# A change to a kernel

A Trainium2 kernel in raw Bass. Each change is traced through the code before it is run; then its result is given, and at the end why.

## The inputs

From the reference program:

~~~python
kernel_name = 'mk_metaformer_d1_conv_nchw128_b10ce7'
~~~

The reference program's inputs, by name, type and shape:

~~~text
x: float32 [2, 128, 64, 64]
L0_conv_b1_offw: float32 [2, 128, 1, 1]
L0_conv_b1_offb: float32 [2]
L0_conv_b1_modw: float32 [1, 128, 1, 1]
L0_conv_b1_modb: float32 [1]
L0_conv_b1_regw: float32 [256, 128, 1, 1]
L0_conv_b1_gng: float32 [256]
L0_conv_b1_gnb: float32 [256]
L0_conv_b2_offw: float32 [2, 128, 1, 1]
L0_conv_b2_offb: float32 [2]
L0_conv_b2_modw: float32 [1, 128, 1, 1]
L0_conv_b2_modb: float32 [1]
L0_conv_b2_regw: float32 [256, 128, 1, 1]
L0_conv_b2_gng: float32 [256]
L0_conv_b2_gnb: float32 [256]
L0_conv_b3_offw: float32 [18, 128, 3, 3]
L0_conv_b3_offb: float32 [18]
L0_conv_b3_modw: float32 [9, 128, 3, 3]
L0_conv_b3_modb: float32 [9]
L0_conv_b3_regw: float32 [256, 128, 3, 3]
L0_conv_b3_gng: float32 [256]
L0_conv_b3_gnb: float32 [256]
L0_conv_b4_offw: float32 [98, 128, 7, 7]
L0_conv_b4_offb: float32 [98]
L0_conv_b4_modw: float32 [49, 128, 7, 7]
L0_conv_b4_modb: float32 [49]
L0_conv_b4_regw: float32 [256, 128, 7, 7]
L0_conv_b4_gng: float32 [256]
L0_conv_b4_gnb: float32 [256]
L0_conv_pool_w: float32 [256, 128, 1, 1]
L0_conv_pool_gng: float32 [256]
L0_conv_pool_gnb: float32 [256]
L0_conv_fuse_w: float32 [128, 1280, 1, 1]
L0_conv_fuse_gng: float32 [128]
L0_conv_fuse_gnb: float32 [128]
L0_ffn_sigma: float32 [16]
L0_ffn_phi: float32 [4096, 16]
L0_ffn_M_u: float32 [4, 3, 128, 128]
L0_ffn_M_phi_plus: float32 [4, 16, 128, 128]
L0_ffn_M_phi_minus: float32 [4, 16, 128, 128]
L0_ffn_log_weights: float32 [4]
L0_ffn_gumbel: float32 [4]
~~~

## The kernel

This version passes the check below. Parts that the changes do not touch are left out, as marked.

~~~python
import concourse.bass as bass
from concourse import mybir
from contextlib import ExitStack
B, C, H, W = 2, 128, 64, 64
HW = H * W
O = 256
TAPS = 49 + 9 + 1 + 1
BRANCHES = ((0, 49), (49, 1), (50, 1), (51, 9))
NBR = len(BRANCHES)
PAD = 3
HP = H + 2 * PAD
TS = H + 3
# ... lines 13 to 19 stand in the diff
HALF = HW // 2
SEG = 4
S = 16
NB = HALF // S
NF = NB
# ... lines 25 to 37 left out
class Steps:
    def __init__(self, eng, sem, base=0):
        self.eng, self.sem, self.base, self.n = eng, sem, base, 0
    def then(self, ins):
        self.n += 1
        ins.then_inc(self.sem, 1)
        self.eng.wait_ge(self.sem, self.base + self.n)
def flat(ap):
    n = len(ap.shape) - 1
    names = " ".join("abcdef"[:n])
    return ap.rearrange(f"p {names} -> p ({names})")
def stage_normalise(nc, x, tables, ident, eps6, xpart, xn, w_om, wom):
    ctx = ExitStack()
    with ctx:
        sb = lambda name, shape, dt=F32: ctx.enter_context(nc.sbuf_tensor(name, shape, dt))
        sem = lambda name: ctx.enter_context(nc.semaphore(name))
        BANKS = 4
        xg = [sb(f"xg{i}", [C, CH]) for i in range(GI)]
        xt = [sb(f"xt{i}", [128, 4, C]) for i in range(GI)]
        stats = sb("ln_stats", [128, GI, 4, 6])
        mv = sb("ln_mv", [128, GI, 4, 2])
        sd = sb("ln_sd", [128, GI, 4])
        rs = sb("ln_rs", [128, GI, 4])
        zero = sb("zero", [TS, 2 * 4 * C])
        xnpad = sb("xnpad", [C, HP, HP])
# ... lines 63 to 67 left out
        x_loaded = [sem(f"x_loaded{i}") for i in range(GI)]
# ... lines 69 to 73 left out
        xn_turned = sem("xn_turned")
        xn_copied = sem("xn_copied")
        summed = sem("x_summed")
        table_written = sem("table_written")
        wom_loaded = sem("wom_loaded")
        xn_stored = sem("xn_stored")
        grid = tables[0].rearrange("(y x) s -> y x s", x=TS)
        work = ExitStack()
        block = work.enter_context(nc.Block())
        def write_table(q, i, half):
            src = xt[i][64 * half:64 * half + 64, :, :]
            for slot, (dy, dx) in enumerate(((0, 0), (0, 1), (1, 0), (1, 1))):
                y0 = 8 * i + half + 2 - dy
                dst = grid[y0:y0 + 7:2, 2 - dx:2 - dx + W, slot * C:(slot + 1) * C]
                q.dma_start(dst.rearrange("t x c -> x t c"), src).then_inc(table_written, 16)
        @block.gpsimd
        def _(pool):
            pool.memset(zero[:], 0.0).then_inc(zero_set, 1)
            pool.memset(xnpad[:], 0.0).then_inc(pad_zeroed, 1)
        @block.sync
        def _(sp):
# ... lines 95 to 101 left out
            sp.dma_start(wom[:], w_om).then_inc(wom_loaded, 16)
            sp.wait_ge(border_written, 64)
            for i in range(GI):
                sp.wait_ge(xn_ready, i + 1)
                write_table(sp, i, 0)
                sp.wait_ge(xn_copied, i + 1)
                lo = 0 if i == 0 else 8 * i + PAD
                hi = HP if i == GI - 1 else 8 * i + PAD + 8
                sp.dma_start(xn[0][:, lo:hi, :], xnpad[:, lo:hi, :]).then_inc(xn_stored, 16)
            sp.wait_ge(table_written, 16 * 8 * GI)
            sp.wait_ge(xn_stored, 16 * GI)
            sp.wait_ge(wom_loaded, 16)
        @block.tensor
        def _(pe):
# ... lines 116 to 124 left out
            for i in range(GI):
                pe.wait_ge(xn_ready, i + 1)
                if i >= BANKS:
                    pe.wait_ge(xn_copied, i - BANKS + 1)
                for j in range(4):
                    last = nc.tensor.transpose(ps_n[i % BANKS][:, 128 * j:128 * j + 128], xt[i][:, j, :], ident[:, :])
                last.then_inc(xn_turned, 1)
# ... lines 132 to 134 left out
        def _(dve):
# ... lines 136 to 144 left out
            def total(i):
                dve.wait_ge(xn_copied, i + 1)
                nc.vector.tensor_reduce(xpart[:, 0, i:i + 1], xnpad[:, 8 * i + PAD:8 * i + PAD + 8, PAD:PAD + W],
                                        AX.XY, ALU.add).then_inc(summed, 1)
# ... lines 149 to 160 left out
            for i in range(GI - 2, GI):
                total(i)
            dve.wait_ge(summed, GI)
        @block.scalar
        def _(act):
            for i in range(GI):
                act.dma_start(xg[i][:, :], x[0, :, i * CH:i * CH + CH]).then_inc(x_loaded[i], 16)
            act.wait_ge(pad_zeroed, 1)
            act.wait_ge(border_written, 64)
            def root(i):
                act.wait_ge(var_ready, i + 1)
                nc.scalar.activation(sd[:, i, :], mv[:, i, :, 1], ACT.Sqrt, bias=eps6[:, 0:1]).then_inc(sd_ready, 1)
            root(0)
            for i in range(GI):
                if i + 1 < GI:
                    root(i + 1)
                act.wait_ge(xn_ready, i + 1)
                write_table(act, i, 1)
                act.wait_ge(xn_turned, i + 1)
                nc.scalar.activation(xnpad[:, 8 * i + PAD:8 * i + PAD + 8, PAD:PAD + W],
                                     ps_n[i % BANKS][:, :].rearrange("p (y x) -> p y x", x=W), ACT.Copy)\
                    .then_inc(xn_copied, 1)
        work.close()
        with nc.Block() as clearing:
            @clearing.sync
            def _(sp):
                for s in x_loaded + [zero_set, border_written, pad_zeroed, x_turned, var_ready, sd_ready,
                                     dve_step, xn_ready, xn_turned, xn_copied, summed, table_written, wom_loaded, xn_stored]:
                    sp.sem_clear(s)
def stage_branches(nc, x, xn, tables, wom, base_om, bias_om, row_off, regw, ident, eps6, om_dram, y_dram, ystats, xpart):
    ctx = ExitStack()
    with ctx:
        sb = lambda name, shape, dt=F32: ctx.enter_context(nc.sbuf_tensor(name, shape, dt))
        sem = lambda name: ctx.enter_context(nc.semaphore(name))
# ... lines 195 to 201 stand in the diff
        fl = sb("fl", [128, 2, TAPS])
        gt = sb("gt", [128, 2, TAPS])
        fr = sb("fr", [128, 2, TAPS])
        a = sb("a", [128, 2, TAPS])
        om_next = sb("om_next", [128, 5, TAPS])
# ... lines 207 to 212 stand in the diff
        yb = [sb(f"yb{h}", [128, 2, CH]) for h in range(3)]
        YB = (0, 1, 2, 1)
        xw = sb("xw", [128, CH])
        xnp = sb("xnp", [C, 8, HP])
        stats1 = sb("stats1", [128, 4, 6])
        mv1 = sb("mv1", [128, 4, 2])
        sd1 = sb("sd1", [128, 4])
        rs1 = sb("rs1", [128, 4])
# ... lines 221 to 231 stand in the diff
        sig_ready = sem("sig_ready")
        sig_used = sem("sig_used")
        step = sem("om_step")
# ... lines 235 to 241 stand in the diff
        paired = sem("paired")
        blended = sem("blended")
        turned = sem("turned")
# ... lines 245 to 257 left out
        xn_turned = sem("x1_xn_turned")
        xn_copied = sem("x1_xn_copied")
        xn_summed = sem("x1_xn_summed")
        xn_stored = sem("x1_xn_stored")
        table_written = sem("x1_table_written")
# ... lines 263 to 269 stand in the diff
        block = ctx.enter_context(nc.Block())
# ... lines 271 to 289 stand in the diff
            return om[0][:, m, c, :] if c < 2 else omw[0][:, 3 * m + c - 2, :]
        @block.sync
# ... lines 292 to 303 stand in the diff
                    .then_inc(spilled, 16)
            def load_om(g):
                sp.wait_ge(spilled, 16 * (4 * g + 4 - AHEAD))
                sp.wait_ge(blended, (g - 1) * TAPS + RING)
# ... lines 308 to 315 left out
            def load_x(c):
                sp.wait_ge(table_written, 16 * 8 * c)
                if c:
                    sp.wait_ge(xn_turned, c)
                sp.dma_start(xw[:, :], x[1, :, c * CH:c * CH + CH]).then_inc(x_loaded, 16)
            def write_table(c):
                sp.wait_ge(xn_ready, c + 1)
                for half in range(2):
                    for slot, (dy, dx) in enumerate(((0, 0), (0, 1), (1, 0), (1, 1))):
                        y0 = 8 * c + half + 2 - dy
                        dst = far[y0:y0 + 7:2, 2 - dx:2 - dx + W, slot * C:(slot + 1) * C]
                        sp.dma_start(dst.rearrange("t x c -> x t c"), xt1[64 * half:64 * half + 64, :, :])\
                            .then_inc(table_written, 16)
# ... lines 329 to 337 stand in the diff
                sp.dma_start(far[y:y + 2, :, :].rearrange("y x s -> (y x s)").rearrange("(p n) -> p n", p=TS),
                             zeros[0:TS, :]).then_inc(far_written, 16)
            for c in (0, TS - 2):
                sp.dma_start(far[2:TS - 2, c:c + 2, :].rearrange("y x s -> y (x s)"), zeros[0:TS - 4, :])\
                    .then_inc(far_written, 16)
# ... lines 343 to 365 stand in the diff
                    load_om(om_at[n])
                if k == 55:
                    for br in range(NBR - 1):
# ... lines 369 to 372 left out
                if c is not None:
                    load_x(c)
                if n == X_FIRST:
                    sp.wait_ge(far_written, 64)
                    sp.sem_inc(stored[2], 16)
                c = chunk_at(n, 5)
                if c is not None:
                    write_table(c)
                c = chunk_at(n, 8)
                if c is not None:
                    store_xn(c)
            for h in range(3):
                sp.wait_ge(stored[h], 16 + 16 * YB.count(h) * NG)
        @block.gpsimd
        def _(pool):
            pool.memset(yb[2][0:TS, :, :], 0.0).then_inc(border_zeroed, 1)
            pool.memset(xnp[:], 0.0).then_inc(pad_zeroed, 1)
            def gather(g, k, j):
                pool.indirect_dma_start(G[k % RING][:, j, :], None, tables[g // GI],
                                        bass.IndirectOffsetOnAxis(ap=om[g % 2][:, j, 0, k:k + 1].bitcast(I32), axis=0))\
# ... lines 393 to 397 left out
            for n in range(RING, NT):
                g, k = divmod(n, TAPS)
                if k == 0:
                    pool.wait_ge(om_loaded[g % 2], 32 * ((g + 1) // 2))
                    if g == GI:
                        pool.wait_ge(table_written, 16 * 8 * GI)
# ... lines 404 to 407 left out
        def _(act):
            act.dma_start(base[:], base_om).then_inc(params, 16)
            act.dma_start(P[:], bias_om.rearrange("(a k) t -> a k t", a=1).to_broadcast([128, 3, TAPS]))\
                .then_inc(params, 16)
            act.dma_start(rowt[:], row_off).then_inc(params, 16)
            act.sem_inc(evacuated, 2)
            def sigmoid(m):
                act.wait_ge(mod_ready, m + 1)
                act.wait_ge(sig_used, m + 1)
                nc.scalar.activation(sg[:, :], P[:, 2, :], ACT.Sigmoid).then_inc(sig_ready, 1)
            def corner0(n):
                g, k = divmod(n, TAPS)
                act.wait_ge(gathered[k % RING], (n // RING) * 64 + 64)
                for j in range(4):
                    last = nc.scalar.activation(G[k % RING][:, j, 0:C], G[k % RING][:, j, 0:C], ACT.Copy,
                                                scale=om[g % 2][:, j, 1, k:k + 1])
                last.then_inc(first_corner, 1)
            def copy_out(n):
# ... lines 426 to 428 left out
                nc.scalar.activation(sT[n % 2][:, :], ps_t[n % 2][:, :], ACT.Copy).then_inc(copied, 1)
            def evacuate(g, br):
                act.wait_ge(summed, g * TAPS + ends[br])
                n = YB.count(YB[br])
                act.wait_ge(stored[YB[br]], g * (16 * n) + 16 * (YB[:br].count(YB[br]) + 1))
                act.wait_ge(measured, g * NBR + (2 if br < NBR - 1 else br + 1))
# ... lines 435 to 440 stand in the diff
            def copy_x(c):
                act.wait_ge(xn_turned, c + 1)
                act.wait_ge(xn_stored, 16 * (2 + c))
                if c:
                    act.wait_ge(xn_summed, c)
                nc.scalar.activation(xnp[:, :, PAD:PAD + W], ps_s[:, :, :].rearrange("p j (y x) -> p (j y) x", x=W),
                                     ACT.Copy).then_inc(xn_copied, 1)
            for m in range(AHEAD):
                sigmoid(m)
            for n in range(NT + LAG + 1):
                g, k = divmod(n, TAPS)
                if n < NT:
                    corner0(n)
                if k - LAG in ends[:NBR - 1]:
                    evacuate(g, ends.index(k - LAG))
                if k == LAG and g:
# ... lines 457 to 465 stand in the diff
                c = chunk_at(n, 6)
                if c is not None:
                    copy_x(c)
        @block.vector
        def _(dve):
            dve.sem_inc(blended, RING)
            dve.sem_inc(measured, 2)
            dve.sem_inc(sig_used, 1)
            dve.wait_ge(params, 48)
            nc.vector.tensor_tensor(base[:], base[:], P[:], ALU.add).then_inc(base_ready, 1)
            dve.wait_ge(base_ready, 1)
            ROW_STEPS, WEIGHT_STEPS = 10, 4
            PER = ROW_STEPS + WEIGHT_STEPS
            row = a[:, 0, :]
# ... lines 480 to 486 stand in the diff
                st.then(nc.vector.tensor_scalar(P[:, 0:2, :], P[:, 0:2, :], 0.0, float(H + 2), ALU.max, ALU.min))
                st.then(nc.vector.tensor_copy(pi[:], P[:, 0:2, :]))
                st.then(nc.vector.tensor_copy(fl[:], pi[:]))
                st.then(nc.vector.tensor_tensor(gt[:], fl[:], P[:, 0:2, :], ALU.is_gt))
                st.then(nc.vector.tensor_tensor(fl[:], fl[:], gt[:], ALU.subtract))
                st.then(nc.vector.tensor_tensor(fr[:], P[:, 0:2, :], fl[:], ALU.subtract))
                st.then(nc.vector.scalar_tensor_tensor(row, fl[:, 0, :], float(TS), fl[:, 1, :], ALU.mult, ALU.add))
                if m > AHEAD:
                    dve.wait_ge(spilled, 16 * (m - AHEAD))
                st.then(nc.vector.tensor_copy(plane(m, 0).bitcast(I32), row))
                assert st.n == ROW_STEPS
            def weights(m):
                st = Steps(dve, step, m * PER + ROW_STEPS)
# ... lines 500 to 502 left out
                dve.sem_inc(sig_used, 1)
# ... lines 504 to 510 left out
                dve.sem_inc(offsets_ready, 1)
            def blend(n):
                g, k = divmod(n, TAPS)
                part = lambda lo, hi: G[k % RING][:, :, lo * C:hi * C].rearrange("p j (c d) -> p j c d", c=hi - lo)
                whole = lambda c: G[k % RING][:, :, c * C:(c + 1) * C]
                dve.wait_ge(gathered[k % RING], (n // RING) * 64 + 64)
                nc.vector.scalar_tensor_tensor(part(1, 4), part(1, 4), 1.0,
# ... lines 518 to 522 left out
                nc.vector.scalar_tensor_tensor(part(0, 2), part(2, 4), 1.0, part(0, 2), ALU.mult, ALU.add)\
# ... lines 524 to 526 left out
                nc.vector.scalar_tensor_tensor(acc[n % 3][:, :, :], whole(1), 1.0, whole(0), ALU.mult, ALU.add)\
# ... lines 528 to 533 left out
            ln = Steps(dve, ln_step)
# ... lines 535 to 549 left out
            def total_x(c):
                dve.wait_ge(xn_copied, c + 1)
                nc.vector.tensor_reduce(xpart[:, 1, c:c + 1], xnp[:, :, PAD:PAD + W], AX.XY, ALU.add)\
                    .then_inc(xn_summed, 1)
            for m in range(AHEAD):
                rows(m)
                weights(m)
            for n in range(NT + 5):
# ... lines 558 to 567 stand in the diff
                    for br in range(NBR - 1):
                        measure(g, br)
                if k == 4 and g:
                    measure(g - 1, NBR - 1)
                c = chunk_at(n, 1)
                if c is not None:
                    measure_x(c)
                c = chunk_at(n, 3)
                if c is not None:
                    normalise_x(c)
                c = chunk_at(n, 8)
                if c is not None:
                    total_x(c)
            dve.wait_ge(measured, NBR * NG + 2)
            dve.wait_ge(xn_summed, GI)
        @block.tensor
# ... lines 584 to 605 stand in the diff
                    pe.wait_ge(copied, n - 1)
                for j in range(4):
                    last = nc.tensor.transpose(ps_t[n % 2][:, 128 * j:128 * j + 128], acc[n % 3][:, j, :], ident[:, :])
                last.then_inc(turned, 1)
            def contract(n):
                g, k = divmod(n, TAPS)
# ... lines 612 to 616 left out
                for half in range(2):
                    last = nc.tensor.matmul(ps_y[:, half, :], R[:, k, 128 * half:128 * half + 128],
                                            sT[n % 2][:, :], start=(k == t0), stop=(k == ends[br] - 1))
                last.then_inc(summed, 1)
            def turn_x(c):
                pe.wait_ge(x_loaded, 16 * (c + 1))
                if c:
                    pe.wait_ge(xn_copied, c)
                for j in range(4):
                    last = nc.tensor.transpose(ps_s[:, j, :], xw[:, 128 * j:128 * j + 128], ident[:, :])
                last.then_inc(x_turned, 1)
            def turn_xn(c):
                pe.wait_ge(xn_ready, c + 1)
# ... lines 630 to 639 stand in the diff
                if n >= LAG and ended:
                    contract(n - LAG)
# ... lines 642 to 650 stand in the diff
                c = chunk_at(n, 5)
                if c is not None:
                    turn_xn(c)
            for n in range(NT - LAG, NT):
                contract(n)
def group_affine(dve, act_sem, st, sq, var, sd, a, b, gm, gamma, beta, ready, nc):
    st.then(nc.vector.tensor_tensor(sq, gm[:, 0, :], gm[:, 0, :], ALU.mult))
    st.then(nc.vector.tensor_tensor(var, gm[:, 1, :], sq, ALU.subtract))
    st.then(nc.vector.tensor_scalar(var, var, 0.0, None, ALU.max))
    dve.sem_inc(ready, 1)
    dve.wait_ge(act_sem, 1)
    st.then(nc.vector.reciprocal(sd, sd))
# ... lines 663 to 665 left out
def stage_fuse(nc, gate, y_dram, ystats, xpart, pool_w, fuse_w, gnp, gnf, blk16, blk8, eps5, fu, fa, fb):
    ctx = ExitStack()
    with ctx:
        sb = lambda name, shape, dt=F32: ctx.enter_context(nc.sbuf_tensor(name, shape, dt))
        sem = lambda name: ctx.enter_context(nc.semaphore(name))
# ... lines 671 to 688 left out
        yin = [sb(f"yin{h}", [128, 2 * NBR, CH]) for h in range(YR)]
        fstats = sb("fstats", [C, NG * 6])
# ... lines 691 to 696 left out
        ps_s = ctx.enter_context(nc.psum_tensor("ps_s", [128, 2, 64], F32))
        ps_f = [ctx.enter_context(nc.psum_tensor(f"ps_f{h}", [C, CH], F32)) for h in range(YR)]
        params = sem("f_params")
        step = sem("f_step")
# ... lines 701 to 719 left out
        block = ctx.enter_context(nc.Block())
        view = lambda t: t.rearrange("p (b n) -> p b n", b=B)
        @block.sync
        def _(sp):
            sp.dma_start(pw[:], pool_w).then_inc(params, 16)
            sp.dma_start(fw[:], fuse_w).then_inc(params, 16)
            sp.dma_start(gp[:], gnp).then_inc(params, 16)
            sp.dma_start(gf[:], gnf).then_inc(params, 16)
            with sp.Fori(0, NG // YR) as i:
                for h in range(YR):
                    sp.wait_ge(fused, i * YR + h + 1)
                    sp.dma_start(yin[h][:], y_dram[bass.ds(i * YR + h, 1), :, :, :, :]
                                 .rearrange("g b h p n -> (g p) (b h) n")).then_inc(y_loaded[h], 16)
        @block.tensor
        def _(pe):
            pe.sem_inc(fused, YR)
# ... lines 736 to 758 left out
            nc.tensor.matmul(ps_s[:, 0, 0:2 * B], blk8[:, :], flat(fme[:]), start=True, stop=True).then_inc(fgm_ready, 1)
        @block.scalar
        def _(act):
            act.sem_inc(fu_ready, YR)
# ... lines 763 to 766 left out
            act.sem_inc(gate, 1)
            with act.Fori(0, B) as b:
                with act.Fori(0, GI // YR) as i:
                    k = b * (GI // YR) + i
                    def copy_out(h):
                        act.wait_ge(fused, k * YR + h + 1 + YR)
                        act.sem_inc(gate, 1)
                        nc.scalar.activation(fu[:, bass.ds(b * HW + i * (YR * CH) + h * CH, CH)], ps_f[h][:, :],
                                             ACT.Identity, bias=bias5[:, bass.ds(b, 1)]).then_inc(fu_ready, 1)
                    for h in range(YR):
                        act.wait_ge(y_loaded[h], k * 16 + 16)
                        act.sem_inc(gate, 1)
# ... lines 779 to 789 left out
        def _(dve):
# ... lines 791 to 810 left out
            dve.sem_inc(ab_ready, 1)
# ... lines 812 to 817 left out
            with dve.Fori(0, NG // YR) as i:
                for h in range(YR):
                    dve.wait_ge(fu_ready, i * YR + h + 1 + YR)
                    dve.sem_inc(gate, 1)
                    nc.vector.bn_stats(fstats[:, bass.ds(i * (6 * YR) + h * 6, 6)],
                                       fu[:, bass.ds(i * (YR * CH) + h * CH, CH)]).then_inc(fu_measured, 1)
            dve.wait_ge(fu_measured, NG)
# ... lines 825 to 829 left out
            nc.vector.tensor_tensor(fme[:, 1, :], fme[:, 1, :], fmv[:, :, 1], ALU.add).then_inc(fme_ready, 1)
# ... lines 831 to 834 left out
def stage_sum(nc, gate, x, fu, fa, fb, accum):
    ctx = ExitStack()
    with ctx:
        sb = lambda name, shape, dt=F32: ctx.enter_context(nc.sbuf_tensor(name, shape, dt))
        sem = lambda name: ctx.enter_context(nc.semaphore(name))
        xg = [sb(f"t_xg{h}", [C, CH]) for h in range(2)]
        rb = [sb(f"t_rb{h}", [C, CH]) for h in range(2)]
        pair = lambda name: [sem(f"{name}{h}") for h in range(2)]
# ... lines 843 to 845 left out
        block = ctx.enter_context(nc.Block())
# ... lines 847 to 849 left out
        def _(sp):
            with sp.Fori(0, B) as b:
                with sp.Fori(0, NH) as i:
                    for h in range(2):
                        sp.wait_ge(t_added[h], b * NH + i + 1)
                        sp.dma_start(xg[h][:, :], x[bass.ds(b, 1), :, bass.ds(i * (2 * CH) + h * CH, CH)]
                                     .rearrange("b c n -> (b c) n")).then_inc(x_loaded[h], 16)
        @block.scalar
        def _(act):
            with act.Fori(0, B) as b:
                with act.Fori(0, NH) as i:
                    for h in range(2):
                        act.wait_ge(t_added[h], b * NH + i + 1)
                        act.sem_inc(gate, 1)
                        nc.scalar.activation(rb[h][:, :], fu[:, bass.ds(b * HW + i * (2 * CH) + h * CH, CH)], ACT.Relu,
                                             bias=fb[:, bass.ds(b, 1)], scale=fa[:, bass.ds(b, 1)])\
                            .then_inc(relu_ready[h], 1)
        @block.vector
        def _(dve):
            for h in range(2):
                dve.sem_inc(t_added[h], 1)
            with dve.Fori(0, B) as b:
                with dve.Fori(0, NH) as i:
                    for h in range(2):
                        k = b * NH + i
                        dve.wait_ge(x_loaded[h], k * 16 + 16)
                        dve.wait_ge(relu_ready[h], k + 1)
                        by_block = lambda t: t[:, :].rearrange("c (n s p) -> c p s n", s=S, p=2)
                        nc.vector.tensor_tensor(
                            accum[:, bass.ds(b * 2, 2), :, bass.ds(i * (2 * NC) + h * NC, NC)],
                            by_block(rb[h]), by_block(xg[h]), ALU.add).then_inc(t_added[h], 1)
def stage_tokens(nc, ident, eps5, accum, uT, dft, dft_edge, spec_dram):
    ctx = ExitStack()
    with ctx:
        sb = lambda name, shape, dt=F32: ctx.enter_context(nc.sbuf_tensor(name, shape, dt))
        sem = lambda name: ctx.enter_context(nc.semaphore(name))
# ... lines 886 to 892 left out
        hi = [sb(f"spec_hi{h}", [128, 2, CH], F32R) for h in range(2)]
        lo = [sb(f"spec_lo{h}", [128, 2, CH], F32R) for h in range(2)]
# ... lines 895 to 916 left out
        step = sem("t_step")
        block = ctx.enter_context(nc.Block())
# ... lines 919 to 926 left out
        def _(sp):
            sp.dma_start(fwd[:], dft.rearrange("n (h m) -> n h m", h=2)).then_inc(params, 16)
            sp.dma_start(fwd_edge[:], dft_edge.rearrange("n (h m) -> n h m", h=2)).then_inc(params, 16)
            for n, (b, p, q) in enumerate(chunks):
                sp.wait_ge(lo_ready, n + 1)
                for half in range(2):
                    for h, t, _ in PARTS:
                        sp.dma_start(bins(b, half, h, (S + 1) * p + 4 * q, 4),
                                     t[n % 2][:, half, :].bitcast(F32)).then_inc(spec_stored[n % 2], 16)
                if p == 1 and q == QS - 1:
                    sp.wait_ge(elo_ready, b + 1)
                    for half in range(2):
                        for h, _, t in PARTS:
                            sp.dma_start(bins(b, half, h, S, 1), t[:, b, half, :].bitcast(F32))\
                                .then_inc(edge_stored, 16)
            for h in range(2):
                sp.wait_ge(spec_stored[h], 6 * 16 * (NCH // 2))
            sp.wait_ge(edge_stored, 6 * 16 * B)
        @block.gpsimd
        def _(pool):
            pool.memset(uT[:, :, 0, 0:1], 0.0).then_inc(edge_zeroed, 1)
        @block.scalar
        def _(act):
# ... lines 950 to 952 left out
            def copy_out(n):
# ... lines 954 to 965 left out
                if p == 1 and q == QS - 1:
                    act.wait_ge(edge_done, b + 1)
                    nc.scalar.activation(ehi[:, b, :, :], ps_e[:, :, :], ACT.Copy).then_inc(ehi_ready, 1)
# ... lines 969 to 1052 left out
def stage_mixtures(nc, phi, dft_taps, m_phi, m_u, sigma, logw, gumbel, accum, uT, mh, ml, hot, kern_dram, t_dram):
    ctx = ExitStack()
    with ctx:
        sb = lambda name, shape, dt=F32: ctx.enter_context(nc.sbuf_tensor(name, shape, dt))
        sem = lambda name: ctx.enter_context(nc.semaphore(name))
# ... lines 1058 to 1074 left out
        pair = lambda name: [sem(f"{name}{h}") for h in range(2)]
        params = sem("s_params")
        phi_loaded = sem("phi_loaded")
        step = sem("s_step")
# ... lines 1079 to 1093 left out
        block = ctx.enter_context(nc.Block())
# ... lines 1095 to 1125 left out
        def _(act):
            act.wait_ge(params, 64)
            act.wait_ge(z_ready, 1)
            nc.scalar.activation(ys[:], lw[:], ACT.Exp, bias=sm[:, 1:2]).then_inc(e_ready, 1)
            nc.scalar.activation(sg[:], sg[:], ACT.Sqrt).then_inc(sig_rooted, 1)
            act.wait_ge(sig_rooted, 1)
            nc.scalar.activation(sg[:], sg[:], ACT.Sqrt).then_inc(sig_rooted, 1)
            for n, (q, c) in enumerate(kernels):
                act.wait_ge(k_done, n + 1)
                nc.scalar.activation(khi[:, q, c, :], ps_k[n % 2][:, :], ACT.Copy).then_inc(k_high, 1)
            act.wait_ge(sig_rooted, 2)
            for k in range(KF):
                c, n = divmod(k, KC)
                act.wait_ge(mt_ready, c + 1)
                nc.scalar.activation(mh[:, :, k, :], mt[c % 2][:, :, n, :], ACT.Copy, scale=sg[:, k:k + 1])\
                    .then_inc(m_rounded, 1)
        @block.vector
        def _(dve):
            dve.sem_inc(added, 2)
# ... lines 1145 to 1174 left out
            def add_regions(hi):
                nonlocal n
                while n < hi:
# ... lines 1178 to 1180 left out
                    nc.vector.tensor_tensor(acc, acc, ps_m[n % 2][:, :, :], ALU.add).then_inc(added, 1)
# ... lines 1182 to 1202 left out
        def _(pe):
# ... lines 1204 to 1210 left out
            for n, (b, p, q) in enumerate(regions):
                pe.wait_ge(added, n + 1)
                for lo, hi, seg in SEGMENTS:
                    for lag in range(3):
                        src, shift = (p - lag) % 2, (p - lag) // 2
# ... lines 1216 to 1220 left out
def stage_spectral(nc, gate, spec_dram, kern_dram, y2_dram, mh, ml, ident):
    ctx = ExitStack()
    with ctx:
        sb = lambda name, shape, dt=F32: ctx.enter_context(nc.sbuf_tensor(name, shape, dt))
        sem = lambda name: ctx.enter_context(nc.semaphore(name))
# ... lines 1226 to 1237 left out
        convolved = sem("sp_convolved")
# ... lines 1239 to 1245 left out
        block = ctx.enter_context(nc.Block())
        SRC = ((0, 2), (1, 0))
        QROW = 2 * 2 * S * KF
        y2_tiles = y2_dram.rearrange("(i t f) p r s e -> i t (f p r s) e", t=4, f=2)
        @block.sync
        def _(sp):
            with sp.Fori(0, B) as b:
                with sp.Fori(0, NF // FG) as g:
                    i = b * (NF // FG) + g
                    for c in range(2):
                        for j in range(FG):
                            sp.wait_ge(convolved, i * (2 * SLOTS) + (SLOTS * c + 2 * j + 2))
                            src = bass.AP(tensor=kern_dram.tensor, offset=c * (QROW // 2),
                                          ap=[[3 * 4 * QROW, NF], [KF, S], [2 * QROW, 6], [QROW, 2], [1, S * KF]])
                            sp.dma_start(tt[j][:, :, :].bitcast(F32), src[bass.ds(g * FG + j, 1), :, :, :, :]
                                         .rearrange("f s h r n -> (f s) h r n")).then_inc(t_loaded[j], 16)
        @block.gpsimd
        def _(pool):
            with pool.Fori(0, NI) as i:
                for j in range(FG):
                    pool.wait_ge(convolved, i * (2 * SLOTS) + (2 * j + 2))
                    for lo, s0, n in ((0, 0, 1), (1, S, 2)):
                        src = bass.AP(tensor=spec_dram.tensor, offset=s0 * C,
                                      ap=[[3 * 2 * EX * C, B * NF], [C, S], [EX * C, 6], [1, n * C]])
                        pool.dma_start(ut[j][:, lo:lo + n, :].rearrange("p a d -> p (a d)").bitcast(F32),
                                       src[bass.ds(i * FG + j, 1), :, :, :]
                                       .rearrange("f s h d -> (f s) h d")).then_inc(u_loaded[j], 16)
# ... lines 1273 to 1275 left out
        def _(act):
            def high(i, c, n):
                act.wait_ge(convolved, i * (2 * SLOTS) + (SLOTS * (c + 1) + n + 1))
                if n == 0:
                    act.wait_ge(mixed, i * 2 + (c + 1))
                act.sem_inc(gate, 1)
                nc.scalar.activation(vh[c][:, n, :, :], spread(ps_v[n % BANKS]), ACT.Copy).then_inc(v_high, 1)
            def copy_y(i, q):
                act.wait_ge(mixed, i * 2 + 4)
                act.sem_inc(gate, 1)
                nc.scalar.activation(yo[:, :], ps_y[q][:, :], ACT.Copy).then_inc(y_copied, 1)
            def copy_yt(i):
                act.wait_ge(y_turned, i + 1)
                act.wait_ge(y_stored, i * 16 + 16)
                act.sem_inc(gate, 1)
                nc.scalar.activation(yt[:, :, :], ps_r[:, :, :], ACT.Copy).then_inc(yt_copied, 1)
# ... lines 1292 to 1294 left out
            act.sem_inc(y_copied, 2)
            act.sem_inc(yt_copied, 1)
            act.sem_inc(y_stored, 16)
# ... lines 1298 to 1322 left out
        def _(dve):
            dve.sem_inc(v_low, BANKS)
            with dve.Fori(0, NI) as i:
                for c in range(2):
                    for n in range(SLOTS):
                        dve.wait_ge(v_high, i * (2 * SLOTS) + (SLOTS * c + n + 1))
                        nc.vector.tensor_tensor(vl[c][:, n, :, :], spread(ps_v[n % BANKS]),
                                                vh[c][:, n, :, :].bitcast(F32), ALU.subtract).then_inc(v_low, 1)
        @block.tensor
        def _(pe):
            pe.sem_inc(convolved, SLOTS)
            pe.sem_inc(mixed, 2)
            def convolve(i, c, n):
                j, p = divmod(n, 2)
                if p == 0:
                    if c == 0:
                        pe.wait_ge(u_loaded[j], i * 32 + 32)
                    pe.wait_ge(t_loaded[j], i * 32 + 16 * (c + 1))
                pe.wait_ge(v_low, i * (2 * SLOTS) + (SLOTS * c + n + 1))
                nc.tensor.matmul(ps_v[n % BANKS][:, :], ut[j][:, SRC[c][p], :], tt[j][:, :, :].rearrange("p r n -> p (r n)"),
                                 start=True, stop=True).then_inc(convolved, 1)
# ... lines 1344 to 1377 left out
def stage_output(nc, y2_dram, t_dram, idft, hot, out):
    ctx = ExitStack()
    with ctx:
        sb = lambda name, shape, dt=F32: ctx.enter_context(nc.sbuf_tensor(name, shape, dt))
        sem = lambda name: ctx.enter_context(nc.semaphore(name))
# ... lines 1383 to 1385 left out
        PS = 2 * S // PARTS
# ... lines 1387 to 1392 left out
        step = sem("out_step")
# ... lines 1394 to 1398 left out
        block = ctx.enter_context(nc.Block())
# ... lines 1400 to 1402 left out
        def _(sp):
            sp.dma_start(inv[:], idft).then_inc(inv_loaded, 16)
            for n, (b, c) in enumerate(parts):
                p, s0 = c // PC, PS * (c % PC)
                if n >= PARTS:
                    sp.wait_ge(inverted, n - PARTS + 1)
                for h in range(2):
                    src = y2_dram[b * NF + 64 * h:b * NF + 64 * h + 64, p, :, s0:s0 + PS, :]
                    sp.dma_start(yd[c][:, h, :, :].rearrange("m s e -> m (s e)"),
                                 src.rearrange("f r s e -> f r (s e)")).then_inc(y_loaded[c], 16)
            for b in range(B):
                sp.wait_ge(added, PARTS * (b + 1))
                for half in range(2):
                    sp.dma_start(out[b, :, HW // 2 * half:HW // 2 * (half + 1)],
                                 ob[b][:, HW // 2 * half:HW // 2 * (half + 1)]).then_inc(o_stored, 16)
            sp.wait_ge(o_stored, 16 * 2 * B)
        @block.scalar
        def _(act):
            for n, (b, c) in enumerate(parts):
                p, s0 = c // PC, PS * (c % PC)
                if n >= PARTS:
                    act.wait_ge(added, n - PARTS + 1)
                act.dma_start(acc[c][:, :, :].rearrange("e s n -> e (s n)"),
                              t_dram[:, 2 * b + p, (S - PS - s0) * NB:(S - s0) * NB]).then_inc(acc_loaded[c], 16)
# ... lines 1427 to 1447 left out
        def _(pe):
            pe.wait_ge(inv_ready, 1)
            for n, (b, c) in enumerate(parts):
                pe.wait_ge(y_loaded[c], 32 * (b + 1))
                if n >= 4:
                    pe.wait_ge(added, n - 3)
                for s in range(PS):
                    for h in range(2):
                        last = nc.tensor.matmul(ps_i[n % 4][:, PS - 1 - s, :], yd[c][:, h, s, :], reach[:, h, :],
                                                start=(h == 0 and s % 4 == 0), stop=(h == 1), skip_group_check=True)
                last.then_inc(inverted, 1)
def program(nc, d):
    ctx = ExitStack()
    with ctx:
        sb = lambda name, shape, dt=F32: ctx.enter_context(nc.sbuf_tensor(name, shape, dt))
        tables = [nc.dram_tensor(f"table{b}", (TROWS, 4 * C), F32, kind="Internal").ap() for b in range(B)]
        xn = [nc.dram_tensor(f"xn{b}", (C, HP, HP), F32, kind="Internal").ap() for b in range(B)]
        om_dram = nc.dram_tensor("om_dram", (NG, 128, 4, 5, TAPS), F32, kind="Internal").ap()
        spec_dram = nc.dram_tensor("spec_dram", (B * NF, 3, 2, EX, C), F32, kind="Internal").ap()
        kern_dram = nc.dram_tensor("kern_dram", (NF, 3, 4, 2, 2 * S * KF), F32, kind="Internal").ap()
        y2_dram = nc.dram_tensor("y2_dram", (B * NF, 2, 2, S, C), F32, kind="Internal").ap()
        t_dram = nc.dram_tensor("t_dram", (C, 2 * B, HALF), F32, kind="Internal").ap()
        y_dram = nc.dram_tensor("y_dram", (NG, NBR, 2, 128, CH), F32, kind="Internal").ap()
        ident = sb("ident", [128, 128])
# ... lines 1472 to 1483 left out
            def _(sp):
                for t, name in ((ident, "ident"), (blk16, "blk16"), (blk8, "blk8")):
                    sp.dma_start(t[:], d[name]).then_inc(const_loaded, 16)
                sp.wait_ge(const_loaded, 48)
            @block.gpsimd
            def _(pool):
                pool.memset(eps6[:], 1e-6)
                pool.memset(eps5[:], 1e-5)
        with nc.sbuf_tensor("wom", [C, 49, 3, TAPS], F32) as wom:
# ... lines 1493 to 1498 left out
        with nc.sbuf_tensor("accum", [C, 2 * B, S, NB], F32) as accum:
            with nc.sbuf_tensor("uT", [C, 2 * B, S + 1, NB], F32) as uT:
                with nc.sbuf_tensor("fu", [C, B * HW], F32) as fu:
# ... lines 1502 to 1509 left out
def kernel(**inputs):
# ... lines 1511 to 1514 left out
    P = "L0_conv_"
# ... lines 1516 to 1520 left out
    base = np.zeros((128, 3, TAPS), f)
    regw = np.zeros((C, TAPS, O), f)
    p = np.arange(128)
    t0 = 0
    for name, k in (("b4", 7), ("b1", 1), ("b2", 1), ("b3", 3)):
        n, lo = k * k, (7 - k) // 2
# ... lines 1527 to 1531 left out
        ky, kx = np.divmod(np.arange(n), k)
# ... lines 1533 to 1580 left out
~~~

## The check

Each version is built for the chip and then run in the instruction-level simulator with its race detector on. The run must end, and the outputs must be finite and agree with the reference within bounds. A version can fail by a data race, a semaphore race, a deadlock, NaN or inf, wrong values, a read of memory that it has not written, or a refusal by the build. The simulator fills memory that was never written with NaN and refuses most reads of bytes that still belong to an earlier tile.

## Change 1, to the kernel above

~~~diff
--- before.py
+++ after.py
@@ -13,7 +13,9 @@
 TROWS = TS * TS
 CH = 512
 GI = HW // CH
-RR = 10
+HR = CH // W + 2 * PAD
+REST = 3 * TAPS - 128
+WIN_TAP = 35
 NG = B * GI
 RING = 6
 KF = 16
@@ -195,7 +197,9 @@
         pair = lambda name: [sem(f"{name}{h}") for h in range(2)]
         base = sb("base", [128, 3, TAPS])
         rowt = sb("rowt", [128, NG * 4])
-        win = sb("win", [C, 7, RR + 1, W])
+        xr = [sb(f"xr{h}", [C, HR, HP]) for h in range(2)]
+        cT = sb("cT", [128, CH])
+        cT2 = sb("cT2", [REST, CH])
         P = sb("P", [128, 3, TAPS])
         sg = sb("sg", [128, TAPS])
         pi = sb("pi", [128, 2, TAPS], I32)
@@ -207,6 +211,7 @@
         om = [sb(f"om{h}", [128, 4, 2, TAPS]) for h in range(2)]
         omw = [sb(f"omw{h}", [128, 4 * 3, TAPS]) for h in range(2)]
         R = sb("R", [C, TAPS, O])
+        first_win = flat(R[:, WIN_TAP:TAPS, :])[:, 0:7 * HR * W].rearrange("c (k r x) -> c k r x", k=7, r=HR)
         G = [sb(f"G{s}", [128, 4, 4 * C]) for s in range(RING)]
         acc = [sb(f"acc{h}", [128, 4, C]) for h in range(3)]
         sT = [sb(f"sT{h}", [C, CH]) for h in range(2)]
@@ -221,11 +226,16 @@
         xt1 = xw[:, :].rearrange("p (j c) -> p j c", j=4)
         ps_y = ctx.enter_context(nc.psum_tensor("ps_y", [128, 2, CH], F32))
         ps_t = [ctx.enter_context(nc.psum_tensor(f"ps_t{h}", [C, CH], F32)) for h in range(2)]
-        ps_o = [ctx.enter_context(nc.psum_tensor(f"ps_o{h}", [128, 3, 128], F32)) for h in range(2)]
+        ps_c = ctx.enter_context(nc.psum_tensor("ps_c", [128, CH], F32))
+        ps_c2 = ctx.enter_context(nc.psum_tensor("ps_c2", [REST, CH], F32))
+        ps_o = ctx.enter_context(nc.psum_tensor("ps_o", [128, 2, 3 * TAPS], F32))
         ps_s = ctx.enter_context(nc.psum_tensor("ps_side", [128, 4, C], F32))
         params = sem("om_params")
         base_ready = sem("base_ready")
-        rows_loaded = pair("rows_loaded")
+        win_loaded = pair("win_loaded")
+        xr_loaded = pair("xr_loaded")
+        convolved = sem("convolved")
+        cT_copied = sem("cT_copied")
         om_done = sem("om_done")
         om_read = sem("om_read")
         mod_ready = sem("mod_ready")
@@ -235,7 +245,7 @@
         offsets_ready = sem("offsets_ready")
         spilled = sem("om_spilled")
         om_loaded = pair("om_loaded")
-        r_loaded = sem("r_loaded")
+        r_loaded = pair("r_loaded")
         gathered = [sem(f"gathered{s}") for s in range(RING)]
         first_corner = sem("first_corner")
         weighted = sem("weighted")
@@ -263,7 +273,6 @@
         ln_step = sem("x1_step")
         NT = NG * TAPS
         NTILE = NG * 4
-        TILE_STEPS = 11
         AHEAD = 4
         LAG = 2
         X_FIRST, X_STEP = 14, 28
@@ -271,19 +280,32 @@
         ends = [t0 + n for t0, n in BRANCHES]
         centre = 24
         conv_taps = sorted(range(49), key=lambda t: (t != centre, t))
-        PAIRS = HP // 2
         far = tables[1].rearrange("(y x) s -> y x s", x=TS)
         def columns(t):
             ky, kx = divmod(t, 7)
             return TAPS if 2 <= ky <= 4 and 2 <= kx <= 4 else 49
-        def tile_at(n, late):
-            m, i = divmod(n - late, TILE_STEPS)
-            return m + AHEAD if i == 0 and 0 <= m < NTILE - AHEAD else None
+        SPAN = [0, 36] + [52] * (NG - 2)
+        BEGIN = [0, 1] + [44 + 56 * i for i in range(NG - 2)]
+        def share_at(n):
+            for gr in range(1, NG):
+                i = n - BEGIN[gr]
+                if 0 <= i < SPAN[gr]:
+                    return gr, 49 * i // SPAN[gr], 49 * (i + 1) // SPAN[gr]
+            return None
+        def group_at(n, late):
+            for gr in range(1, NG):
+                if n == BEGIN[gr] + SPAN[gr] + late:
+                    return gr
+            return None
+        def tile_at(n, late, step):
+            for gr in range(1, NG):
+                j, i = divmod(n - BEGIN[gr] - SPAN[gr] - late, step)
+                if i == 0 and 0 <= j < 4:
+                    return 4 * gr + j
+            return None
         def chunk_at(n, late):
             c, i = divmod(n - X_FIRST - late, X_STEP)
             return c if i == 0 and 0 <= c < GI else None
-        def rows_count(p):
-            return sum(16 * (2 + (q % 5 == 0)) for q in range(p % 2, p + 1, 2))
         def plane(m, c):
             if m >= AHEAD:
                 return om_next[:, c, :]
@@ -292,12 +314,17 @@
         def _(sp):
             for h in range(2):
                 sp.sem_inc(stored[h], 16)
-            def load_rows(p):
-                b, q = divmod(p, PAIRS)
-                s = 2 * (p % 5)
-                for row, slot in ((0, s), (1, s + 1)) if s else ((0, s), (1, s + 1), (0, RR)):
-                    src = bass.AP(tensor=xn[b].tensor, offset=(2 * q + row) * HP, ap=[[HP * HP, C], [1, 7], [1, W]])
-                    sp.dma_start(win[:, :, slot, :], src).then_inc(rows_loaded[p % 2], 16)
+            def load_win(r):
+                src = bass.AP(tensor=xn[0].tensor, offset=r * HP, ap=[[HP * HP, C], [1, 7], [1, W]])
+                sp.dma_start(first_win[:, :, r, :], src).then_inc(win_loaded[r // 8], 16)
+            def load_xr(gr):
+                b, i = divmod(gr, GI)
+                if gr >= 3:
+                    sp.wait_ge(convolved, gr - 2)
+                if gr == GI:
+                    sp.wait_ge(xn_stored, 16 * (2 + GI))
+                sp.dma_start(flat(xr[gr % 2][:]), xn[b][:, 8 * i:8 * i + HR, :].rearrange("c y x -> c (y x)"))\
+                    .then_inc(xr_loaded[gr % 2], 16)
             def spill(m):
                 sp.wait_ge(offsets_ready, m + 1)
                 sp.dma_start(om_dram[m // 4, :, m % 4, :, :].rearrange("p a t -> p (a t)"), flat(om_next[:]))\
@@ -329,9 +356,11 @@
             def store_xn(c):
                 sp.wait_ge(xn_copied, c + 1)
                 sp.dma_start(xn[1][:, 8 * c + PAD:8 * c + PAD + 8, :], xnp[:, :, :]).then_inc(xn_stored, 16)
-            for p in range(5):
-                load_rows(p)
-            sp.dma_start(R[:], regw).then_inc(r_loaded, 16)
+            for r in range(HR):
+                load_win(r)
+            sp.dma_start(R[:, 0:WIN_TAP, :], regw[:, 0:WIN_TAP, :]).then_inc(r_loaded[0], 16)
+            for gr in (1, 2):
+                load_xr(gr)
             sp.wait_ge(border_zeroed, 1)
             zeros = flat(yb[2][:])
             for y in (0, TS - 2):
@@ -343,23 +372,15 @@
             sp.wait_ge(pad_zeroed, 1)
             for lo in (0, HP - PAD):
                 sp.dma_start(xn[1][:, lo:lo + PAD, :], xnp[:, 0:PAD, :]).then_inc(xn_stored, 16)
-            om_at = {max((g - 1) * TAPS + 4, 4 * TILE_STEPS * g + 6): g for g in range(1, NG)}
-            for t in range(1, AHEAD):
-                sp.wait_ge(om_done, t)
-                load_rows(t + 4)
+            sp.wait_ge(om_done, AHEAD)
+            sp.dma_start(R[:, WIN_TAP:TAPS, :], regw[:, WIN_TAP:TAPS, :]).then_inc(r_loaded[1], 16)
+            om_at = {max((g - 1) * TAPS + 4, BEGIN[g] + SPAN[g] + 13): g for g in range(1, NG)}
             for n in range(NT + 5):
                 g, k = divmod(n, TAPS)
-                m = tile_at(n, 0) if n else AHEAD
-                if m is not None:
-                    sp.wait_ge(om_done, m)
-                    b, t = divmod(m - 1, NTILE // 2)
-                    for q in range(t, t + 1 if t < NTILE // 2 - 1 else PAIRS):
-                        p = PAIRS * b + q + 5
-                        if p < 2 * PAIRS:
-                            if p == PAIRS:
-                                sp.wait_ge(xn_stored, 16 * (2 + GI))
-                            load_rows(p)
-                m = tile_at(n, TILE_STEPS + 4)
+                gr = group_at(n, 1)
+                if gr is not None and gr + 2 < NG:
+                    load_xr(gr + 2)
+                m = tile_at(n, 6, 2)
                 if m is not None:
                     spill(m)
                 if n in om_at:
@@ -435,6 +456,12 @@
                 for half in range(2):
                     last = nc.scalar.activation(yb[YB[br]][:, half, :], ps_y[:, half, :], ACT.Copy)
                 last.then_inc(evacuated, 1)
+            def copy_conv(gr):
+                act.wait_ge(convolved, gr)
+                if gr > 1:
+                    act.wait_ge(om_done, 4 * gr)
+                nc.scalar.activation(cT[:, :], ps_c[:, :], ACT.Copy)
+                nc.scalar.activation(cT2[:, :], ps_c2[:, :], ACT.Copy).then_inc(cT_copied, 1)
             def root_x(c):
                 act.wait_ge(var_ready, c + 1)
                 nc.scalar.activation(sd1[:, :], mv1[:, :, 1], ACT.Sqrt, bias=eps6[:, 0:1]).then_inc(sd_ready, 1)
@@ -457,9 +484,12 @@
                     evacuate(g - 1, NBR - 1)
                 if LAG <= n < NT + LAG:
                     copy_out(n - LAG)
-                m = tile_at(n, TILE_STEPS + 2)
+                m = tile_at(n, 5, 2)
                 if m is not None:
                     sigmoid(m)
+                gr = group_at(n, 1)
+                if gr is not None:
+                    copy_conv(gr)
                 c = chunk_at(n, 2)
                 if c is not None:
                     root_x(c)
@@ -480,7 +510,7 @@
             def rows(m):
                 st = Steps(dve, step, m * PER)
                 dve.wait_ge(om_done, m + 1)
-                st.then(nc.vector.tensor_tensor(P[:], ps_o[m % 2][:, :, 0:TAPS], base[:], ALU.add))
+                st.then(nc.vector.tensor_tensor(P[:], ps_o[:, m % 2, :].rearrange("p (a t) -> p a t", a=3), base[:], ALU.add))
                 dve.sem_inc(om_read, 1)
                 dve.sem_inc(mod_ready, 1)
                 st.then(nc.vector.tensor_scalar(P[:, 0, :], P[:, 0, :], rowt[:, m:m + 1], 0.0, ALU.add, ALU.max))
@@ -558,10 +588,10 @@
                 g, k = divmod(n, TAPS)
                 if n < NT:
                     blend(n)
-                m = tile_at(n, TILE_STEPS + 1)
+                m = tile_at(n, 4, 2)
                 if m is not None:
                     rows(m)
-                m = tile_at(n, TILE_STEPS + 3)
+                m = tile_at(n, 5, 2)
                 if m is not None:
                     weights(m)
                 if k == 54:
@@ -584,22 +614,39 @@
         def _(pe):
             pe.sem_inc(turned, 3)
             pe.sem_inc(om_read, 2)
-            def convolve(m, lo, hi):
-                b, t = divmod(m, NTILE // 2)
-                if lo == 0:
-                    p = PAIRS * b + t + (4 if t == 0 else 3)
-                    for q in (p - 1, p):
-                        pe.wait_ge(rows_loaded[q % 2], rows_count(q))
-                    pe.wait_ge(om_read, m + 1)
-                for tap in conv_taps[lo:hi]:
+            def convolve_first(m):
+                pe.wait_ge(win_loaded[0], 16 * 8)
+                if m:
+                    pe.wait_ge(win_loaded[1], 16 * (HR - 8))
+                pe.wait_ge(om_read, m + 1)
+                out = ps_o[:, m % 2, :].rearrange("p (a t) -> p a t", a=3)
+                for tap in conv_taps:
                     ky, kx = divmod(tap, 7)
-                    s = (HP * b + 2 * t + ky) % RR
-                    last = nc.tensor.matmul(ps_o[m % 2][:, :, 0:columns(tap)],
-                                            win[:, kx, s:s + 2, :].rearrange("c y x -> c (y x)"),
+                    last = nc.tensor.matmul(out[:, :, 0:columns(tap)],
+                                            first_win[:, kx, 2 * m + ky:2 * m + ky + 2, :].rearrange("c y x -> c (y x)"),
                                             wom[:, tap, :, 0:columns(tap)], start=(tap == centre),
                                             stop=(tap == conv_taps[-1]), skip_group_check=True)
+                last.then_inc(om_done, 1)
+            def convolve(gr, lo, hi):
+                if lo == 0:
+                    pe.wait_ge(xr_loaded[gr % 2], 16 * ((gr + 1) // 2))
+                    if gr > 1:
+                        pe.wait_ge(cT_copied, gr - 1)
+                for tap in range(lo, hi):
+                    ky, kx = divmod(tap, 7)
+                    rows = xr[gr % 2][:, ky:ky + 8, kx:kx + W]
+                    cols = wom[:, tap, :, :].rearrange("c a t -> c (a t)")
+                    nc.tensor.matmul(ps_c[:, :], cols[:, 0:128], rows, start=(tap == 0), stop=(tap == 48))
+                    last = nc.tensor.matmul(ps_c2[:, :], cols[:, 128:128 + REST], rows, start=(tap == 0), stop=(tap == 48))
                 if hi == 49:
-                    last.then_inc(om_done, 1)
+                    last.then_inc(convolved, 1)
+            def turn_conv(m):
+                gr, j = divmod(m, 4)
+                pe.wait_ge(cT_copied, gr)
+                pe.wait_ge(om_read, m + 1)
+                nc.tensor.transpose(ps_o[:, m % 2, 0:128], cT[:, 128 * j:128 * j + 128], ident[:, :])
+                nc.tensor.transpose(ps_o[:, m % 2, 128:128 + REST], cT2[:, 128 * j:128 * j + 128],
+                                    ident[0:REST, 0:REST]).then_inc(om_done, 1)
             def turn(n):
                 pe.wait_ge(blended, n + 1 + RING)
                 if n >= 2:
@@ -630,10 +677,9 @@
                 for j in range(4):
                     last = nc.tensor.transpose(ps_s[:, j, :], xt1[:, j, :], ident[:, :])
                 last.then_inc(xn_turned, 1)
-            share = lambda i: 49 * i // (TILE_STEPS - 1)
             for m in range(AHEAD):
-                convolve(m, 0, 49)
-            pe.wait_ge(r_loaded, 16)
+                convolve_first(m)
+            pe.wait_ge(r_loaded[0], 16)
             for n in range(NT):
                 g, k = divmod(n, TAPS)
                 ended = k in [(e + 1) % TAPS for e in ends]
@@ -642,9 +688,14 @@
                 turn(n)
                 if n >= LAG and not ended:
                     contract(n - LAG)
-                m, i = divmod(n, TILE_STEPS)
-                if m < NTILE - AHEAD and i:
-                    convolve(m + AHEAD, share(i - 1), share(i))
+                part = share_at(n)
+                if part is not None and part[1] < part[2]:
+                    convolve(*part)
+                m = tile_at(n, 2, 1)
+                if m is not None:
+                    turn_conv(m)
+                if n == WIN_TAP - 2:
+                    pe.wait_ge(r_loaded[1], 16)
                 c = chunk_at(n, 0)
                 if c is not None:
                     turn_x(c)
~~~

### Trace

1. The hunks in order.
- Constants: `RR` goes; `HR` = 8 + 6 = 14, `REST` = 180 − 128 = 52, `WIN_TAP` = 35.
- SBUF: `win` goes; `xr[0..1]` [128,14,70], `cT` [128,512], `cT2` [52,512] come.
- `first_win` aliases taps 35 to 59 of `R`.
- PSUM: two `ps_o` tensors become one [128,2,180]; `ps_c`, `ps_c2` are new. Semaphores `win_loaded`, `xr_loaded`, `convolved`, `cT_copied` replace `rows_loaded`.
- `r_loaded` becomes a pair.
- Schedule: `SPAN`, `BEGIN`, `share_at`, `group_at`, a new `tile_at`.
- Sync: `load_win`, `load_xr`, `R` loaded in two parts, new times for `spill` and `load_om`.
- Scalar: `copy_conv`, new time for `sigmoid`.
- Vector: `rows` reads `ps_o[:, m % 2, :]`; new times for `rows` and `weights`.
- Tensor: `convolve_first`, `convolve`, `turn_conv`, a wait on `r_loaded[1]`.

2. Space. SBUF loses 7·11·64·4 = 19712 bytes per partition and gains 7840 + 2048 + 2048 = 11936, so it shrinks. PSUM in bytes per partition: `ps_y` 4096, `ps_t` 4096, `ps_c` 2048, `ps_c2` 2048, `ps_o` 2·180·4 = 1440, `ps_s` 2048. The sum is 15776 of 16384, eight banks with `ps_o` taking one. It fits.

3. Where do the halves of `ps_o` lie? The tensors before it fill six whole banks, so `ps_o` begins at a bank start. Half 0 is bytes 0 to 719 and half 1 is bytes 720 to 1439, both on all 128 partitions. The two halves share one bank in every quadrant, where the passing code had a tensor for each.

4. Can TensorE write one half while VectorE reads the other? TensorE starts with `pe.sem_inc(om_read, 2)`.
- m = 0: `pe.wait_ge(om_read, m + 1)` needs 1 and has 2. 49 matmuls write half 0 and `om_done` becomes 1.
- m = 1: the wait needs 2, already met by the initial credit; `win_loaded[1]` needs 96, which depends on DMAs alone. 49 matmuls write half 1.
- VectorE `rows(0)`: `dve.wait_ge(om_done, m + 1)` needs 1, then `tensor_tensor(P[:], ps_o[:, m % 2, :]...` reads half 0 and only afterwards does `dve.sem_inc(om_read, 1)`.

Both engines are released by the end of m = 0, and no wait sets one after the other. The same holds at m = 2: it needs `om_read` 3, which `rows(0)` gives, while `rows(1)` reads half 1. The Trainium skill's "PSUM — Partial Sum Buffer" states that two engines on one bank and quadrant collide even at disjoint columns, and that the guard has to go by bank, not by address. The credit of 2 guards by address only. This is an unordered write and read of one bank.

5. Does it recur later? `turn_conv(5)` needs `om_read` 6, given by `rows(3)`, while `rows(4)` reads half 0 on `om_done` 5. In the last group, `turn_conv(61)` needs 62, given by `rows(59)`, and is unordered against `rows(60)`. The conflict returns in every group.

6. Do the written-bits spoil a sum? `start=(tap == centre)` clears the bits of the whole bank but not the data. Groups in `ps_o` follow one another, and the skill's "TensorE: Matmul & The Clock Gate" states that matmuls start and end in program order. No group is open when the next begins. The centre tap comes first with 60 columns, so all 180 columns are written before narrower taps add. `ps_c` and `ps_c2` have a bank each, with start at tap 0 and stop at tap 48.

7. The alias of `R`. 25 taps × 256 = 6400 elements hold 7·14·64 = 6272. `load_win` writes rows 0 to 13: eight increments on `win_loaded[0]` (128) and six on `win_loaded[1]` (96), and both waits ask for the full count. m = 0 reads rows up to 7, m = 3 up to 2·3 + 6 + 1 = 13. Is the window overwritten early? `sp.wait_ge(om_done, AHEAD)` holds the second load of `R` until the fourth tile's last matmul is complete. TensorE waits on `r_loaded[1]` at n = 33, and `contract(35)` comes at n = 37.

8. `xr` and its counts. Group 1 waits `xr_loaded[1]` ≥ 16, group 2 `xr_loaded[0]` ≥ 16, group 3 `xr_loaded[1]` ≥ 32, group 8 `xr_loaded[0]` ≥ 64 (loads 2, 4, 6, 8), group 15 `xr_loaded[1]` ≥ 128 (eight odd loads). Reloads wait `convolved` ≥ gr − 2, the previous reader, so each semaphore has one DMA in flight. Rows reach 8·7 + 14 = 70 = `HP`. `load_xr(8)` comes at n = 268 + 52 + 1 = 321, after `store_xn(7)` at 14 + 8 + 196 = 218, and waits for `xn_stored` 160, the full count.

9. `ps_c`, `cT` and operands. `convolve(gr)` waits `cT_copied` ≥ gr − 1 before overwriting. `copy_conv(gr)` waits `convolved` ≥ gr and `om_done` ≥ 4·gr, which covers the transposes that read `cT` for group gr − 1. The increment sits on the second copy, on a queue the PSUM page calls strict FIFO. The matmuls write 512 fp32 columns, one bank each, from SBUF operands with 128 and 52 weight columns. The transposes write 128 + 52 = 180 columns, with a 52×52 identity for `cT2`. The moving operand is a strided 8×64 view; the Trainium skill does not say how the builder treats it, so no finding rests on that.

10. Does the schedule close a cycle? Group 1: shares at n = 1 to 36, `copy_conv` at 38, `turn_conv` at 39 to 42, `rows` at 41, 43, 45, 47, `sigmoid` and `weights` one step later, `spill` at 43 to 49, `load_om(1)` at 50, ahead of use at 60. Group 2 loads at 109 for use at 120, group 8 at 445 for 480, group 15 at max(844, 837) = 844 for 900. `turn_conv(7)` at TensorE n = 42 needs `rows(5)` at VectorE n = 43, hence `blend(43)`. The waits inside `blend` on `turned` are left out. The printed credit `pe.sem_inc(turned, 3)` with three `acc` buffers points to `turn(40)`, already issued. `rows(5)` raises `om_read` before its wait on `spilled`. The printed lines show no cycle.

11. Removed waits. `rows_loaded` and the per-tile `om_done` waits on Sync guarded `win`, which is gone; steps 7 and 8 cover its replacements.

12. Weighing. Space, the alias, the counts and the schedule hold on the printed lines. One fault stands: the two halves of `ps_o` share a bank while `om_read` lets TensorE run a tile ahead of VectorE. It is met in the prologue, at `convolve_first(1)` against `rows(0)`, and the missing order is there on every schedule. The forecast is a PSUM bank conflict reported as a data race.

Verdict before the run: it fails with a data race (chance of passing: 14 in 100).

### Result

The version failed with a data race.

~~~text
PsumBankConflict: PSUM bank conflict (core 0): DVE READ(ps_o) and the earlier PE WRITE(ps_o) both use PSUM bank 6, partitions 0-31, and nothing orders them: the earlier instruction is PE instruction #123 and engine DVE is only synchronized with PE instructions through #113.
Prior Instruction I-32275 :  PE Matmult out=[dt.float32@ps_o_set+180:[[360, 128], [60, 3], [1, 49]]] in=[dt.float32@wom_set+1440:[[8820, 128], [60, 3], [1, 49]], dt.float32@R_set+10048:[[15360, 128], [1, 128]]] start_tensor_calc=False stop_tensor_calc=False tile_size=(128, 128) tile_position=(0, 0) 
Current Instruction I-21820 : DVE TensorTensor wait:S[om_done]>=1 out=[dt.float32@P_set:[[180, 128], [1, 180]]] in=[dt.float32@ps_o_set:[[360, 128], [1, 180]], dt.float32@base_set:[[180, 128], [1, 180]]] op=AluOpType.add  update:S[om_step]++1
~~~

## Trying a fix

Step 4 found it. The read of `ps_o` waiting for `om_done` 1 is `rows(0)`. PE #123, writing at offset +180, is in `convolve_first(1)`; DVE is ordered only through #113. The credit of 2 must become 1, since all eight banks are taken.

~~~diff
--- before.py
+++ after.py
@@ -614,5 +614,5 @@
         def _(pe):
             pe.sem_inc(turned, 3)
-            pe.sem_inc(om_read, 2)
+            pe.sem_inc(om_read, 1)
             def convolve_first(m):
                 pe.wait_ge(win_loaded[0], 16 * 8)
@@ -692,5 +692,5 @@
                 if part is not None and part[1] < part[2]:
                     convolve(*part)
-                m = tile_at(n, 2, 1)
+                m = tile_at(n, 2, 2)
                 if m is not None:
                     turn_conv(m)
~~~

Each write of tile m now follows `rows(m - 1)`, and each read follows `om_done`. With the old spacing, `turn_conv(63)` at 829 would need `rows(62)` at 832, behind an evacuation at 831 needing `contract(828)` at 830: likely a deadlock. Step 2 puts that transpose at 832, still ahead of `rows(63)` at 834. PSUM does not grow. Left-out waits and a fault hidden by the early stop remain the main risks. Chance of passing: 80 in 100.

The patched version stopped with an error in the simulator.

~~~text
RuntimeError: Attempt to wait on semaphore #175 inverted but uncleared and last updated by x1_step
~~~

### A second try, on top of the first

The run shows the bank fault gone: simulation got past `stage_branches` to a fault the early stop had hidden. `inverted`, in `stage_output`, received number 175, last updated as `x1_step` and never cleared. In `stage_branches` the change replaces three semaphores (`rows_loaded` two, `r_loaded` one) by eight: `win_loaded`, `xr_loaded` and `r_loaded` two each, `convolved` and `cT_copied`. That is five more. Likely numbers are reused in order of release; `stage_normalise` clears its own, and five extra move the later stages onto those of `stage_branches`. `x1_step` is its last printed semaphore, so an ExitStack releases it first, then `x1_table_written` and the others in reverse. A repair must close the Block and clear that tail, as `stage_normalise` does; this keeps the new semaphores.

~~~diff
--- before.py
+++ after.py
@@ -277,5 +277,6 @@
         LAG = 2
         X_FIRST, X_STEP = 14, 28
-        block = ctx.enter_context(nc.Block())
+        work = ExitStack()
+        block = work.enter_context(nc.Block())
         ends = [t0 + n for t0, n in BRANCHES]
         centre = 24
@@ -705,4 +706,11 @@
             for n in range(NT - LAG, NT):
                 contract(n)
+        work.close()
+        with nc.Block() as clearing:
+            @clearing.sync
+            def _(sp):
+                for s in (ln_step, table_written, xn_stored, xn_summed, xn_copied, xn_turned,
+                          x_loaded, x_turned, var_ready, sd_ready, xn_ready):
+                    sp.sem_clear(s)
 def group_affine(dve, act_sem, st, sq, var, sd, a, b, gm, gamma, beta, ready, nc):
     st.then(nc.vector.tensor_tensor(sq, gm[:, 0, :], gm[:, 0, :], ALU.mult))
~~~

Five extra numbers should reach at most the last five of `stage_branches`, and eleven are cleared after its Block ends. The DMA semaphores among them reach full counts that some engine awaits: `x_loaded` 128, `table_written` 1024, `xn_stored` 160. The risks are a second Block that takes numbers itself, a release order other than supposed, and a wrong value not yet compared. No memory is added, so the clear probably suffices. Chance of passing: 80 in 100.

The patched version passed the check.

The simulator accepted the credit of 1, then the clears; the patched version was not run on a chip. Both faults are cured. TensorE gives up running a tile ahead of VectorE on `ps_o`, so half 1 serves no purpose. `tile_at(n, 2, 2)` was never tested alone, and its deadlock argument rests on waits left out of `blend`. The message shows that the number of `x1_step` has to be cleared. The order in which numbers come back was a guess, so no run shows which of the other ten clears are needed.

## Why change 1 failed

The rule comes from the Trainium skill, "PSUM — Partial Sum Buffer": two engines on one bank and quadrant collide even at disjoint columns, so the guard goes by bank. In the earlier kernel the credit of 2 was safe because `ps_o[0]` and `ps_o[1]` were separate tensors, likely a bank each. That page reports an error status and wrong reads on trn2, so a chip would be harmed where the two accesses overlap (not run).

The second fault has its own rule: a semaphore number that still holds an old count when it is handed out again must be cleared first, because its waits count from zero and an old count can release them early. The Trainium skill's overview gives 256 semaphores per NeuronCore. Before the change no wait of the passing run met an uncleared number, although `stage_branches` printed no clears; most likely the five more semaphores used up that margin, but the lines that hand out the numbers are not printed.

The trace in hindsight. Step 4 decided the first run, and step 3, which counted six banks ahead of `ps_o`, holds with it. The later conflicts of step 5 were not reached; the credit of 1 closes them too. The second fault was outside the trace: step 1 listed the new semaphores, but no step counted them or asked what later stages would receive, so the weighing in step 12 found one fault where there were two. Step 10 had to guess at the left-out waits in `blend`; the passing run shows no deadlock in the patched version with its wider spacing, and says nothing of the old spacing. Step 9 left the strided moving operand open; the build accepted it, since the simulator ran.

To carry over. When two PSUM buffers are merged into halves of one tensor, add up the bytes per partition; if both halves fall in one 2 KiB bank on the same partitions, TensorE's write of one half and another engine's access to the other need an order. Lower the credit that lets them overlap, or give each half its own bank where one is free. When a change adds semaphores to a stage, count them as well, and clear those whose numbers a later stage can receive.
